# A change to a kernel

A Trainium2 kernel in raw Bass for eight cores. Each change is traced through the code before it is run; then its result is given, and at the end why.

## The inputs

From the reference program:

~~~python
kernel_name = 'mk_flamingo_gated_d2_seqx_r4_15be9a'
~~~

The reference program's inputs, by name, type and shape, before any split over the cores:

~~~text
x: float32 [8, 256, 512]
fside_S2_0: float32 [256]
ctx_2048: float32 [8, 256, 512]
g_xattn: float32 [2]
g_ffn: float32 [2]
L0_xattn_k: float32 [32, 512]
L0_ffn_router_w: float32 [512, 16]
L0_ffn_router_b: float32 [16]
L0_ffn_expert_w: float32 [512, 512]
L0_ffn_expert_b: float32 [512]
L1_xattn_Wq: float32 [512, 512]
L1_xattn_bq: float32 [512]
L1_xattn_Wkv: float32 [512, 1024]
L1_xattn_bkv: float32 [1024]
L1_xattn_Wp: float32 [512, 512]
L1_xattn_bp: float32 [512]
L1_ffn_weight: float32 [512, 512]
L1_ffn_bias: float32 [512]
~~~

## The kernel

This version passes the check below. Parts that the changes do not touch are left out, as marked.

~~~python
from contextlib import ExitStack
import numpy as np
import concourse.bass as bass
from concourse import mybir
ALU = mybir.AluOpType
ACT = mybir.ActivationFunctionType
AX = mybir.AxisListType
F32 = mybir.dt.float32
F32R = mybir.dt.float32r
BF16 = mybir.dt.bfloat16
FP16 = mybir.dt.float16
I32 = mybir.dt.int32
I16 = mybir.dt.int16
P = 128
BATCH, SEQ, D = 8, 256, 512
# ... lines 16 to 18 left out
NQ = SEQ // P
NC = D // P
# ... lines 21 to 26 left out
HEADS, HD = 16, 32
GROUP = 4
# ... lines 29 to 41 left out
def allocate(nc, ctx):
# ... lines 43 to 46 left out
    def place(first, tiles=1):
# ... lines 48 to 61 left out
    m.ident = sb("ident", [P, P])
# ... lines 63 to 71 left out
    m.gates = sb("gates", [P, 4])
# ... lines 73 to 87 left out
    m.psum = ctx.enter_context(nc.psum_tensor("psum", [P, 8, 512], F32))
# ... lines 89 to 111 left out
    m.pT = b[:, 2048:4096].bitcast(BF16).rearrange("p (u n) -> p u n", u=2)
    m.w_p, m.w_f = (b[:, i * 2048:(i + 1) * 2048].rearrange("p (c n) -> p c n", c=NC) for i in (2, 3))
# ... lines 114 to 118 left out
    m.cn, m.x3 = after_keys[0:2]
    small = sb("small", [P, P])[:]
    m.sums, m.row_scale, m.q_amax, m.q_inv, m.q_scale = (small[:, i * HEADS:(i + 1) * HEADS] for i in range(5))
    m.ln_query, m.ln_last = small[:, 96:106], small[:, 117:122]
    m.least, m.bias, m.f_scale, m.ln_consts = small[:, 106:110], small[:, 110:112], small[:, 112:113], small[:, 113:117]
# ... lines 124 to 158 left out
    m.o, m.oT = flat[:, 0:D], flat[:, D:2 * D]
# ... lines 160 to 170 left out
def load_and_transpose(nc, m, io, sem):
# ... lines 172 to 212 left out
    ps = m.psum
# ... lines 214 to 216 left out
    with nc.Block() as block:
        @block.sync
        def _(sp):
# ... lines 220 to 253 left out
        def _(dve):
# ... lines 255 to 299 left out
        def _(pool):
# ... lines 301 to 319 left out
        def _(pe):
# ... lines 321 to 357 left out
        def _(act):
# ... lines 359 to 388 left out
def convolve(nc, m, io, sem):
# ... lines 390 to 414 left out
    with nc.Block() as block:
        @block.sync
        def _(sp):
# ... lines 418 to 425 left out
        def _(act):
# ... lines 427 to 437 left out
        def _(pool):
# ... lines 439 to 455 left out
        def _(pe):
# ... lines 457 to 480 left out
        def _(dve):
# ... lines 482 to 496 left out
            def finish():
# ... lines 498 to 500 left out
                for n in range(NC):
# ... lines 502 to 505 left out
                    nc.vector.tensor_tensor(z, y, turned(g)[:, cbs].unsqueeze(2).to_broadcast([P, CHUNK, GW, GW]), ALU.mult).then_inc(last_gated, 1)
                    dve.wait_ge(last_gated, n + 1)
                    nc.vector.tensor_reduce(out[:, cbs, g, :], z, AX.X, ALU.add).then_inc(mixed, 1)
# ... lines 509 to 516 left out
            def mix(g):
                dve.wait_ge(gated, g + 1)
                nc.vector.tensor_reduce(out[:, :, g, :], four(m.z), AX.X, ALU.add).then_inc(mixed, 1)
# ... lines 520 to 527 left out
def mix_route_and_project(nc, m, io, sem):
# ... lines 529 to 577 left out
    ps = m.psum
    mixT, cT = by_tile(m.mixT), by_tile(m.cT)
    flat = m.scores.rearrange("p t e -> p (t e)")
    heads = [P, HEADS, HD]
# ... lines 582 to 592 left out
    VALUE_BEATS, BEATS = 2 * NT, 4 * NT
# ... lines 594 to 605 left out
    SCALED_THERE = [t for t in range(NT) if t not in SCALED_HERE]
    FIRST_BESIDE = NT - 2 - len(SCALED_THERE)
    ROUND = [VALUE_BEATS + 7 + 2 * (FIRST_BESIDE + max(SCALED_THERE.index(t) for t in (2 * g, 2 * g + 1) if t in SCALED_THERE)) for g in range(NT // 2)]
# ... lines 609 to 612 left out
    def by_head(t):
        return t.rearrange("p (h d) -> p h d", h=HEADS)
# ... lines 615 to 619 left out
        step, rest = divmod(2 * (b - SCORES) + half, SPACING)
# ... lines 621 to 625 left out
    def round_values(dve, g):
        dve.wait_ge(v_rows_ready, 1)
        tiles = (2 * g, 2 * g + 1)
        for t in tiles:
            if t in SCALED_HERE:
                nc.vector.tensor_tensor(m.values[:, t, :], m.values[:, t, :], m.v_top[:], ALU.mult).then_inc(scaled_here, 1)
        for t in tiles:
            if t in SCALED_HERE:
                dve.wait_ge(scaled_here, SCALED_HERE.index(t) + 1)
            else:
                dve.wait_ge(scaled_there, SCALED_THERE.index(t) + 1)
            if t:
                dve.wait_ge(v_rounded, t)
            nc.vector.tensor_scalar(m.v_int[t], m.values[:, t, :], MAGIC, MAGIC, ALU.add, ALU.subtract).then_inc(v_rounded, 1)
    programs = Core()
    def sync(sp):
        sp.dma_start(m.values_bias, io["L1_xattn_bkv"][D:2 * D].partition_broadcast(P)).then_inc(values_bias_loaded, 16)
        sp.dma_start(m.k_bias_given, io["L1_xattn_bkv"][0:D].partition_broadcast(3)).then_inc(k_bias_loaded, 16)
        sp.dma_start(m.raw, io["L1_ffn_weight"].rearrange("(c p) n -> p c n", p=P)).then_inc(weight_loaded, 16)
        sp.wait_ge(normed, NT - NQ)
        sp.wait_ge(staged, NT)
        sp.dma_start(m.w_e, io["L0_ffn_expert_w"].rearrange("(c p) n -> p c n", p=P)).then_inc(m.experts_loaded, 16)
        sp.dma_start(m.b_e, io["L0_ffn_expert_b"].unsqueeze(0)).then_inc(m.experts_loaded, 16)
# ... lines 649 to 652 left out
        sp.dma_start(m.b_q, io["L1_xattn_bq"].unsqueeze(0)).then_inc(query_loaded, 16)
        sp.wait_ge(keys_done, NT)
        sp.dma_start(m.w_p, io["L1_xattn_Wp"].rearrange("(c p) n -> p c n", p=P)).then_inc(later_loaded, 16)
    def gpsimd(pool, tail):
# ... lines 657 to 662 left out
        def split_bias(given, rest, parts, loaded, step):
# ... lines 664 to 666 left out
            nc.gpsimd.tensor_tensor(rest, given, parts[0], ALU.subtract).then_inc(step, 1)
# ... lines 668 to 670 left out
            nc.gpsimd.tensor_tensor(rest, rest, parts[1], ALU.subtract).then_inc(step, 1)
# ... lines 672 to 679 left out
        def split(t):
            k, parts = by_head(m.k_work[t % K_BUFFERS]), m.k_parts[:, t % 2]
            pool.wait_ge(k_high, 2 * t + 1)
            nc.gpsimd.tensor_tensor(k, k, parts[:, :, 0, :], ALU.subtract).then_inc(k_rest, 1)
# ... lines 684 to 686 left out
            nc.gpsimd.tensor_tensor(parts[:, :, 2, :], k, parts[:, :, 1, :], ALU.subtract).then_inc(k_rest, 1)
        split_bias(m.k_bias_given, m.k_bias_rest, m.k_bias_parts, k_bias_loaded, k_bias_step)
        for b in range(END):
# ... lines 690 to 693 left out
            if b == SOFTMAX:
                pool.wait_ge(normed, NT - NQ)
# ... lines 696 to 829 left out
    def vector(dve, tail):
# ... lines 831 to 835 left out
        def add_mixed(r):
            dve.wait_ge(mixT_back, r + 1)
            nc.vector.scalar_tensor_tensor(m.x[:, r, :], TURNED[r % TURNS], m.gates[:, 0:1], m.x[:, r, :],
                                           ALU.mult, ALU.add).then_inc(mix_added, 1)
# ... lines 840 to 842 left out
        def aggregate(tiles, counted):
# ... lines 844 to 847 left out
            nc.vector.tensor_scalar(m.var_eps[:, tiles.start:tiles.stop], m.mean_var[:, tiles.start:tiles.stop, 1],
                                    LN_EPS, None, ALU.add).then_inc(norm_stats, 1)
        def normalise(i):
# ... lines 851 to 854 left out
            nc.vector.tensor_scalar(m.norm_stage[:, i % 4, :], m.x[:, r, :], m.mean_var[:, r, 0:1],
                                    m.rstd[:, r, :], ALU.subtract, ALU.mult).then_inc(normed, 1)
        def softmax():
# ... lines 858 to 860 left out
            nc.vector.tensor_tensor(m.scores, LOGITS, m.router_b[:].unsqueeze(1).to_broadcast(shape), ALU.add).then_inc(logits_taken, 1)
# ... lines 862 to 864 left out
            nc.vector.tensor_tensor(m.scores, m.scores, top.unsqueeze(2).to_broadcast(shape), ALU.subtract).then_inc(route_step, 1)
            dve.wait_ge(exp_done, 1)
            nc.vector.tensor_reduce(whole, m.scores, AX.X, ALU.add).then_inc(route_step, 1)
            dve.wait_ge(route_step, 3)
            nc.vector.reciprocal(top, whole).then_inc(route_step, 1)
            dve.wait_ge(route_step, 4)
            nc.vector.tensor_tensor(m.scores, m.scores, top.unsqueeze(2).to_broadcast(shape), ALU.mult).then_inc(route_step, 1)
# ... lines 872 to 880 left out
        def decide(step):
            cand = m.cand[:, step % 2, 3:4].to_broadcast([P, 4])
            dve.wait_ge(total_done, step + 1)
            nc.vector.tensor_scalar(m.reached[:], TOTAL, CAP - 0.5, None, ALU.is_ge, ALU.add, accum_out=m.digit[:]).then_inc(digit_step, 1)
# ... lines 885 to 894 left out
        def choose():
            dve.wait_ge(cand_ready, STEPS + 1)
            nc.vector.tensor_scalar(eq, st, tau, None, ALU.is_equal).then_inc(choose_step, 1)
            nc.vector.tensor_scalar(ch, st, tau, None, ALU.is_gt, ALU.add, accum_out=m.count[:, 1:2]).then_inc(choose_step, 1)
            dve.wait_ge(choose_step, 2)
            nc.vector.tensor_reduce(m.count[:, 2:4], m.equal, AX.X, ALU.add).then_inc(choose_step, 1)
            for half in range(2):
                nc.vector.tensor_tensor_scan(m.rank[:, half, :], m.ones[:], m.equal[:, half, :], 0.0, ALU.mult, ALU.add).then_inc(choose_step, 1)
        def admit():
            room = m.count[:, 4:5]
            dve.wait_ge(choose_pe, 1)
            nc.vector.tensor_scalar(room, COUNTS[:, 0:1], -1.0, float(CAP), ALU.mult, ALU.add).then_inc(choose_step, 1)
            dve.wait_ge(choose_step, 6)
            nc.vector.tensor_scalar(m.count[:, 5:7], EARLIER, room, -1.0, ALU.subtract, ALU.mult).then_inc(choose_step, 1)
# ... lines 909 to 913 left out
            nc.vector.tensor_tensor(m.chosen, m.chosen, m.rank, ALU.add).then_inc(choose_step, 1)
            dve.wait_ge(choose_step, 10)
            nc.vector.tensor_tensor(m.chosen, m.chosen, m.scoresT, ALU.mult).then_inc(choose_step, 1)
        def weigh_tokens():
            dve.wait_ge(choose_pe, 2)
            nc.vector.tensor_scalar(m.token_w[:, :, 0], WEIGHTS, m.gates[:, 2:3], None, ALU.mult).then_inc(choose_step, 1)
            dve.wait_ge(choose_step, 12)
        def ternary(part):
            total, guarded, inverse = (m.tmp16[:, 2 * NT + i:2 * NT + i + 1] for i in range(3))
            if part == 0:
                dve.wait_ge(weight_loaded, 16)
                nc.vector.tensor_reduce(total, m.raw, AX.XY, ALU.add, apply_absolute_value=True).then_inc(tern, 1)
            if part == 1:
                dve.wait_ge(tern_pe, 1)
                nc.vector.tensor_scalar(m.ternary_scale[:], SUM, 1.0 / (D * D), None, ALU.mult).then_inc(tern, 1)
                dve.wait_ge(tern, 2)
                nc.vector.tensor_scalar(guarded, m.ternary_scale[:], 1e-10, None, ALU.add).then_inc(tern, 1)
                dve.wait_ge(tern, 3)
                nc.vector.reciprocal(inverse, guarded).then_inc(tern, 1)
                dve.wait_ge(tern, 4)
                nc.vector.tensor_scalar(m.quant, m.raw, inverse, MAGIC, ALU.mult, ALU.add).then_inc(tern, 1)
            if part == 2:
                dve.wait_ge(tern, 5)
                nc.vector.tensor_scalar(m.raw, m.quant, MAGIC, 1.0, ALU.subtract, ALU.min).then_inc(tern, 1)
# ... lines 938 to 940 left out
        def scale_keys(t):
            dve.wait_ge(keys_done, t + 1)
            nc.vector.tensor_reduce(amax[t % 2], by_head(KEYS[:, t % 2, :]), AX.X, ALU.max, apply_absolute_value=True).then_inc(k_scale_step, 1)
# ... lines 944 to 948 left out
            nc.vector.reciprocal(k_inv[t % 2], k_scale[t % 2]).then_inc(k_scale_step, 1)
        def round_keys(t):
            k_int = by_head(m.k_int[:, t % 2, :])
            dve.wait_ge(k_scale_step, 3 * t + 3)
            nc.vector.tensor_tensor(k_int, by_head(KEYS[:, t % 2, :]), over_head(k_inv[t % 2]), ALU.mult).then_inc(keys_scaled, 1)
# ... lines 954 to 956 left out
            nc.vector.tensor_tensor(by_head(m.k_work[t % K_BUFFERS]), k_int, over_head(k_scale[t % 2]), ALU.mult).then_inc(k_rescaled, 1)
        def split_last():
# ... lines 959 to 963 left out
            nc.vector.tensor_tensor(k, k, parts[:, :, 0, :], ALU.subtract).then_inc(last_step, 1)
# ... lines 965 to 967 left out
            nc.vector.tensor_tensor(parts[:, :, 2, :], k, parts[:, :, 1, :], ALU.subtract).then_inc(last_step, 1)
        def take_values(t):
            dve.wait_ge(values_done, t + 1)
            nc.vector.tensor_tensor(m.values[:, t, :], VALUES[:, t % 2, :], m.values_bias, ALU.add).then_inc(values_taken, 1)
# ... lines 972 to 975 left out
        def value_scales():
# ... lines 977 to 982 left out
            nc.vector.reciprocal(v_inv, v_scale).then_inc(v_amax_step, 1)
            dve.wait_ge(v_amax_step, 3)
            for c in range(NC):
                nc.vector.tensor_scalar(m.v_top[:, c * P:(c + 1) * P], m.ident[:], v_inv[:, c:c + 1], None, ALU.mult).then_inc(v_amax_step, 1)
# ... lines 987 to 989 left out
        for b in range(END):
# ... lines 991 to 1033 left out
                round_keys(key_turn(b) - 1)
            if b == BEATS + 1:
                split_last()
            if b == BEATS + 3:
                dve.wait_ge(keysT_done, SPARED + 1)
                nc.vector.tensor_copy(keys_of(SPARED), spare_kTb).then_inc(spared_taken, 1)
# ... lines 1040 to 1046 stand in the diff
            if r >= 2:
                act.wait_ge(mixT_back, r - 1)
            nc.scalar.copy(m.mix_stage[:, r % 2, :].rearrange("p (c k) -> p c k", c=NC), mixT[:, :, r, :]).then_inc(staged, 1)
        def take_magnitudes(t):
            act.wait_ge(values_taken, t + 1)
            if t >= 2:
                act.wait_ge(v_step, t)
            nc.scalar.activation(m.magnitudes[:, t % 2, :], m.values[:, t, :], ACT.Abs).then_inc(magnitudes_ready, 1)
        def take_normed(i):
            act.wait_ge(normT_done, i + 1)
            nc.scalar.copy(xT(i), TURNED[(NT + i) % TURNS]).then_inc(normT_taken, 1)
        def high(t):
# ... lines 1059 to 1061 left out
            nc.scalar.copy(m.k_parts[:, t % 2, :, 0, :], by_head(m.k_work[t % K_BUFFERS])).then_inc(k_high, 1)
        def middle(t):
            act.wait_ge(k_rest, 2 * t + 1)
            nc.scalar.copy(m.k_parts[:, t % 2, :, 1, :], by_head(m.k_work[t % K_BUFFERS])).then_inc(k_high, 1)
        def take_keys(t):
            act.wait_ge(keysT_done, t + 1)
            taken = HEADS // 2 if t == LAST else HEADS
            nc.scalar.copy(keys_of(t)[:, 0:taken, :], kTb[:, 0:taken, :]).then_inc(keysT_taken, 1)
        stage_mixed(0)
        stage_mixed(1)
        for b in range(END):
# ... lines 1073 to 1081 left out
            if b == SCORES + 1:
                for r in range(NQ):
                    act.wait_ge(experts_done, r + 1)
                    nc.scalar.copy(m.expert_rows[r], EXPERTS[:, r, :]).then_inc(m.experts_taken, 1)
            if b + 1 in REACH:
                take_magnitudes(REACH.index(b + 1))
            if b == RANGE + 6:
                act.wait_ge(v_pe, 2)
                nc.scalar.copy(m.v_top[:], ROWS).then_inc(v_rows_ready, 1)
# ... lines 1091 to 1098 left out
    programs.round_values, programs.ROUNDED = round_values, len(ROUND)
# ... lines 1100 to 1103 left out
def attend(nc, m, io, sem, before):
# ... lines 1105 to 1108 left out
    drained = sem("drained")
    bias_ready = sem("bias_ready")
    weighed = sem("weighed")
# ... lines 1112 to 1114 left out
    summed = sem("summed")
# ... lines 1116 to 1128 left out
    qT0_ready = sem("queries_low_ready")
    qT1_ready = sem("queries_high_ready")
    q_scale_ready = sem("query_scale_ready")
    low_scaled = sem("low_rows_scaled")
    high_scaled = sem("high_rows_scaled")
# ... lines 1134 to 1139 stand in the diff
    c_squares = sem("last_in_squares")
    c_moments = sem("last_in_moments")
    c_normed = sem("last_in_normed")
    c_turned = sem("last_in_turned")
    c_copied = sem("last_in_copied")
    f_done = sem("last_done")
    out_ready = sem("out_ready")
    end_step = sem("last_tile_step")
    end_rstd_ready = sem("last_tile_rstd_ready")
    stored = sem("stored")
    ps = m.psum
    S = [ps[:, 0:2, :].rearrange("p b n -> p (b n)"), ps[:, 2:4, :].rearrange("p b n -> p (b n)")]
    T = [ps[:, 4 + i, :].bitcast(FP16) for i in range(2)]
# ... lines 1153 to 1158 stand in the diff
    half = 2 * D
    WEIGH, BEATS = before.WEIGH, before.BEATS
    def wait(engine, semaphore, value):
        if not isinstance(value, int) or value > 0:
            engine.wait_ge(semaphore, value)
    def at(tile, number):
        return isinstance(tile, int) and tile == number
    def over_head(t):
        return t.unsqueeze(2).to_broadcast([P, HEADS, HD])
    def by_head(t):
        return t.rearrange("p (h d) -> p h d", h=HEADS)
    def stages(it, queries=(), projection=(), last=()):
        steps = {}
        edge = isinstance(it, int)
        for runs, table, tile in ((not edge or it + 1 < NQ, queries, it + 1),
                                  (not edge or it >= 1, projection, it - 1), (not edge or it >= 1, last, it - 1)):
# ... lines 1175 to 1178 left out
        for step, tile in steps.get(place, ()):
            step(tile)
    def run(engine, prologue, slots, epilogue):
        prologue()
        for it in range(NQ):
            slots(it)
        epilogue()
    with nc.Block() as block:
        @block.sync
        def _(sp):
            before.sync(sp)
            for e in range(NQ):
                sp.wait_ge(out_ready, e + 1)
                sp.dma_start(out_dram[e], m.x[:, e, :]).then_inc(stored, 16)
            sp.wait_ge(stored, 16 * NQ)
        @block.tensor
        def _(pe):
            def scores(it, h, u):
                n = HEADS * it + h
                tile, head = (it + 1, 0) if h == HEADS else (it, h)
                wait(pe, drained, 2 * n - 1 + u)
                if u == 0 and head == 0:
                    pe.wait_ge(qT0_ready, tile + 1)
                if u == 0 and head == HEADS // 2:
                    pe.wait_ge(qT1_ready, tile + 1)
                for j in range(2):
                    last = nc.tensor.matmul(S[u][:, j * D:(j + 1) * D], m.qT[head // (HEADS // 2)][:, head % (HEADS // 2), :],
                                            m.keysT[u][:, NC * j:NC * (j + 1), head, :], start=True, stop=True)
                last.then_inc(scores_done, 1)
            def turn(it, h):
                n = HEADS * it + h
                pe.wait_ge(weighed, n + 1)
                for i, emptied in enumerate((pT_first, pT_second)):
                    wait(pe, emptied, n)
# ... lines 1213 to 1217 left out
            def values(it, h):
                n = HEADS * it + h
                head = h % HEADS
                tile = it if 0 <= h < HEADS else it - 1
                pe.wait_ge(pT_first, n + 1)
                pe.wait_ge(pT_second, n + 1)
                if head == 0:
                    wait(pe, o_taken, tile)
                for j in range(NT):
                    last = nc.tensor.matmul(O[:, head * HD:(head + 1) * HD], m.pT[:, h % 2, j * P:(j + 1) * P],
                                            m.v_int[j][:, head * HD:(head + 1) * HD], start=(j == 0), stop=(j == NT - 1))
                last.then_inc(summed, 1)
            def turn_rows(src):
                for c in range(NC):
                    last = nc.tensor.transpose(MISC[:, c * P:(c + 1) * P], src[:, c * P:(c + 1) * P], m.ident[:])
                return last
            def layer(places, begin, src, weight, done, bias=None):
                def chunk(c):
                    def step(tile):
                        if c == 0:
                            begin(tile)
                        if c == 0 and bias is not None:
                            nc.tensor.matmul(MISC, m.ones[BIAS_ROW:BIAS_ROW + 1, :], bias, start=True, stop=False)
                        product = nc.tensor.matmul(MISC, src[:, c * P:(c + 1) * P], weight[:, c, :],
                                                   start=(c == 0 and bias is None), stop=(c == NC - 1))
                        if c == NC - 1:
                            product.then_inc(done, 1)
# ... lines 1245 to 1252 left out
            def turn_query_in(q):
                pe.wait_ge(b_normed, q + 1)
                wait(pe, qT1_ready, q)
# ... lines 1256 to 1258 left out
            def turn_attention(e):
                pe.wait_ge(o_taken, e + 1)
                if e + 2 <= NQ:
                    pe.wait_ge(qT1_ready, e + 2)
                else:
                    pe.wait_ge(out_ready, e)
                turn_rows(m.o).then_inc(o_turned, 1)
            def begin_projection(e):
# ... lines 1267 to 1272 stand in the diff
            def begin_last(f):
                pe.wait_ge(c_copied, f + 1)
            def turn_queries_low(q):
                pe.wait_ge(q_rounded, 3 * q + 3)
                for j in range(HEADS // 2):
# ... lines 1278 to 1281 left out
            projection = ((5, turn_attention), *layer((6, 6.5, 7, 7.5), begin_projection, m.oT, m.w_p, p_done))
            last = ((12, turn_last_in), *layer((13, 13.5, 14, 14.5), begin_last, m.oT, m.w_f, f_done))
            def prologue():
                turn_in, *chunks, turn_low = (lambda step=step: step(0) for _, step in queries)
                def first_scores():
                    pe.wait_ge(before.keysT_taken, NT // 2)
                    pe.wait_ge(before.keys_scaled, NT)
# ... lines 1289 to 1292 left out
                before.tensor(pe, {WEIGH + 5: [begin], WEIGH + 8: chunks[0:2], WEIGH + 9: chunks[2:4], WEIGH + 16: [turn_low],
                                   BEATS + 4: [first_scores]})
                pe.wait_ge(before.keysT_taken, NT - 1)
                pe.wait_ge(before.spared_taken, 2)
                scores(-1, HEADS, 1)
            def slots(it):
                steps = stages(it, queries, projection, last)
                first, final = at(it, 0), at(it, NQ - 1)
                for s in range(HEADS):
                    if not first or s >= 2:
# ... lines 1303 to 1308 left out
                    if first and s == 3:
                        pe.wait_ge(v_rounded, NT)
                    if not first or s >= 3:
                        values(it, s - 3)
                    if not final or s < HEADS - 1:
                        scores(it, s + 1, 1)
                    do(steps, s + 0.5)
# ... lines 1316 to 1326 stand in the diff
        @block.vector
        def _(dve):
            def drain(it, h):
                n = HEADS * it + h
                wait(dve, weighed, n - 1)
                if h == 0:
                    dve.wait_ge(q_scale_ready, it + 1)
                for u in range(2):
                    dve.wait_ge(scores_done, 2 * n + u + 1)
                    nc.vector.tensor_scalar(m.s_drained[:, h % 2, u * half:(u + 1) * half], S[u], m.q_scale[:, h:h + 1], None,
                                            ALU.mult, ALU.min, accum_out=m.least[:, 2 * (h % 2) + u:2 * (h % 2) + u + 1]).then_inc(drained, 1)
            def empty_second(it, h):
                n = HEADS * it + h
                dve.wait_ge(turned, 2 * n + 2)
                wait(dve, summed, n - 1)
                nc.vector.tensor_copy(m.pT[:, h % 2, half:2 * half], T[1].bitcast(I16)).then_inc(pT_second, 1)
            def shift(it, h):
                n = HEADS * it + h
                u = h % 2
                dve.wait_ge(drained, 2 * n + 2)
                nc.vector.tensor_scalar(m.bias[:, u:u + 1], m.least[:, 2 * u:2 * u + 1], m.least[:, 2 * u + 1:2 * u + 2], LN255,
                                        ALU.min, ALU.add).then_inc(bias_ready, 1)
            def add_experts(r):
                dve.wait_ge(m.experts_taken, r + 1)
                row = m.x[:, r, :]
                nc.vector.scalar_tensor_tensor(row, m.expert_rows[r], m.token_w[:, r, :], row, ALU.mult, ALU.add).then_inc(x2_ready, 1)
# ... lines 1353 to 1357 left out
                nc.vector.tensor_scalar(m.var_eps[:, r:r + 1], m.mean_var[:, r, 1:2], LN_EPS, None, ALU.add).then_inc(b_moments, 1)
            def norm_query_in(q):
# ... lines 1360 to 1363 left out
                nc.vector.tensor_scalar(m.xn, row, m.mean_var[:, q, 0:1], m.rstd[:, q, :], ALU.subtract, ALU.mult).then_inc(b_normed, 1)
                dve.wait_ge(b_normed, q + 1)
                dve.wait_ge(prepared, 1)
                nc.vector.tensor_tensor(row, row, m.b_p, ALU.add).then_inc(x2_kept, 1)
            def greatest_query(q):
                dve.wait_ge(q_done, q + 1)
                wait(dve, q_scale_ready, q)
                nc.vector.tensor_reduce(m.q_amax, by_head(MISC), AX.X, ALU.max, apply_absolute_value=True).then_inc(q_scale_step, 1)
# ... lines 1372 to 1374 left out
            def invert_scale(q):
                dve.wait_ge(q_scale_step, 3 * q + 2)
                nc.vector.reciprocal(m.q_inv, m.q_amax).then_inc(q_scale_step, 1)
            def next_scale(q):
                dve.wait_ge(q_scale_step, 3 * q + 3)
                wait(dve, drained, 2 * HEADS * q)
                nc.vector.tensor_scalar(m.q_scale, m.q_amax, -SCALE, None, ALU.mult).then_inc(q_scale_ready, 1)
            def scale_low(it):
                dve.wait_ge(weighed, HEADS * it + HEADS // 2)
                wait(dve, o_taken, it)
                nc.vector.reciprocal(m.row_scale[:, 0:HEADS // 2], m.sums[:, 0:HEADS // 2]).then_inc(low_scaled, 1)
            def scale_high(e):
                dve.wait_ge(weighed, HEADS * (e + 1))
                nc.vector.reciprocal(m.row_scale[:, HEADS // 2:], m.sums[:, HEADS // 2:]).then_inc(high_scaled, 1)
            def take_attention(e):
                dve.wait_ge(summed, HEADS * (e + 1))
                dve.wait_ge(low_scaled, e + 1)
# ... lines 1392 to 1422 stand in the diff
                nc.vector.tensor_scalar(m.b_p, m.b_p, m.gates[:, 1:2], None, ALU.mult)
                nc.vector.tensor_scalar(m.b_f, m.b_f, m.gates[:, 3:4], None, ALU.mult)
                nc.vector.tensor_tensor(m.f_scale, m.gates[:, 3:4], m.ternary_scale[:], ALU.mult).then_inc(prepared, 1)
            def round_first():
                dve.wait_ge(q_taken, 1)
                dve.wait_ge(q_scale_step, 3)
                nc.vector.tensor_tensor(by_head(m.q_work), by_head(m.q_work), over_head(m.q_inv), ALU.mult).then_inc(q_rounded, 1)
                dve.wait_ge(q_rounded, 1)
                nc.vector.tensor_scalar(m.q_work, m.q_work, MAGIC, None, ALU.add).then_inc(q_rounded, 1)
                dve.wait_ge(q_rounded, 2)
                nc.vector.tensor_scalar(m.q_int, by_head(m.q_work).unsqueeze(2).to_broadcast([P, HEADS, 3, HD]), MAGIC, None,
                                        ALU.subtract).then_inc(q_rounded, 1)
            def prologue():
                greatest, scale, invert, following = (lambda step=step: step(0) for _, step in queries)
                before.vector(dve, {WEIGH - 5: [prepare], WEIGH: [lambda: add_experts(0)], WEIGH + 3: [lambda: norm_query_in(0)],
                                    WEIGH + 11: [greatest, scale, invert],
                                    WEIGH + 14: [round_first, following], WEIGH + 2: [lambda: add_experts(1)], WEIGH + 10: [lambda: norm_query_in(1)]})
            def slots(it):
                steps = stages(it, queries, projection, last)
                first = at(it, 0)
# ... lines 1443 to 1448 stand in the diff
                    shift(it, s)
                    do(steps, s + 0.5)
# ... lines 1451 to 1460 stand in the diff
        @block.gpsimd
        def _(pool):
            def constant(column):
                return m.ln_consts[:, column:column + 1]
            def mean(ln, added, moments, tile):
                pool.wait_ge(added, tile + 1)
                nc.gpsimd.tensor_tensor(ln[1], ln[0], constant(0), ALU.mult).then_inc(moments, 1)
            def deviation(ln, squares, moments, tile):
# ... lines 1469 to 1471 left out
                nc.gpsimd.tensor_tensor(ln[3], ln[3], constant(2), ALU.add).then_inc(moments, 1)
                pool.wait_ge(moments, 4 * tile + 3)
                nc.gpsimd.tensor_tensor(ln[4], ln[3], m.minus_half[:, 0:1], ALU.pow).then_inc(moments, 1)
            def normalise(ln, dst, src, moments, normed, tile):
                pool.wait_ge(moments, 4 * tile + 4)
                nc.gpsimd.tensor_tensor(dst, src, ln[1].to_broadcast([P, D]), ALU.add).then_inc(normed, 1)
                pool.wait_ge(normed, 2 * tile + 1)
                nc.gpsimd.tensor_tensor(dst, dst, ln[4].to_broadcast([P, D]), ALU.mult).then_inc(normed, 1)
            def keep(src, bias, tile, kept):
                nc.gpsimd.tensor_tensor(src, src, bias, ALU.add).then_inc(kept, 1)
                pool.wait_ge(kept, 2 * tile + 1)
                nc.gpsimd.tensor_copy(m.x[:, tile, :], src).then_inc(kept, 1)
            def last_mean(f):
                mean(LN_LAST, x3_ready, c_moments, f)
            def last_deviation(f):
                deviation(LN_LAST, c_squares, c_moments, f)
            def norm_last_in(f):
                normalise(LN_LAST, m.cn, m.x3, c_moments, c_normed, f)
                keep(m.x3, m.b_f, f, x3_kept)
            def round_queries(q):
                pool.wait_ge(q_taken, q + 1)
                pool.wait_ge(q_scale_step, 3 * q + 3)
                nc.gpsimd.tensor_tensor(by_head(m.q_work), by_head(m.q_work), over_head(m.q_inv), ALU.mult).then_inc(q_rounded, 1)
                pool.wait_ge(q_rounded, 3 * q + 1)
                nc.gpsimd.tensor_tensor(m.q_work, m.q_work, constant(3).to_broadcast([P, D]), ALU.add).then_inc(q_rounded, 1)
                pool.wait_ge(q_rounded, 3 * q + 2)
                wait(pool, q1_turned, q)
                shape = [P, HEADS, 3, HD]
                nc.gpsimd.tensor_tensor(m.q_int, by_head(m.q_work).unsqueeze(2).to_broadcast(shape),
                                        constant(3).unsqueeze(2).unsqueeze(3).to_broadcast(shape), ALU.subtract).then_inc(q_rounded, 1)
            queries = ((10, round_queries),)
            projection = ((9, last_mean), (9.5, last_deviation), (10, norm_last_in))
            def constants():
                for column, value in enumerate((-1.0 / D, 1.0 / D, LN_EPS, MAGIC)):
# ... lines 1506 to 1509 left out
            def prologue():
                before.gpsimd(pool, {0: [constants], WEIGH + 1: [lambda: query_deviation(0)], WEIGH + 3: [lambda: query_deviation(1)]})
# ... lines 1512 to 1514 left out
                for c in range(NC):
                    nc.gpsimd.tensor_scalar(m.w_p[:, c, :], m.w_p[:, c, :], m.v_scale[:, c:c + 1], None, ALU.mult)
                nc.gpsimd.tensor_copy(m.w_f, m.ternary[:]).then_inc(prepared, 1)
            def slots(it):
                steps = stages(it, queries, projection)
                for s in range(HEADS):
# ... lines 1521 to 1527 stand in the diff
        def _(act):
            def weigh(it, h):
                n = HEADS * it + h
                head = h % HEADS
                tile = it if h >= 0 else it - 1
                act.wait_ge(bias_ready, n + 1)
                wait(act, turned, 2 * n - 2)
                if head == 0:
                    wait(act, low_scaled, tile)
                if head == HEADS // 2:
                    wait(act, high_scaled, tile)
                nc.scalar.activation(m.n_int[:, h % 2, :], m.s_drained[:, h % 2, :], ACT.Exp, bias=m.bias[:, h % 2:h % 2 + 1],
                                     scale=-1.0, accum_out=m.sums[:, head:head + 1]).then_inc(weighed, 1)
            def empty_first(it, h):
                n = HEADS * it + h
                act.wait_ge(turned, 2 * n + 1)
                wait(act, summed, n - 1)
                nc.scalar.copy(m.pT[:, h % 2, 0:half], T[0].bitcast(I16)).then_inc(pT_first, 1)
            def copy_query_in(q):
                act.wait_ge(b_turned, q + 1)
                nc.scalar.copy(m.xT, MISC).then_inc(b_copied, 1)
            def copy_queries(q):
                act.wait_ge(q_scale_step, 3 * q + 1)
                wait(act, q_rounded, 3 * q)
                nc.scalar.copy(m.q_work, MISC).then_inc(q_taken, 1)
            def copy_queries_low(q):
                act.wait_ge(q0_turned, q + 1)
                wait(act, drained, 2 * HEADS * q - HEADS)
                nc.scalar.copy(m.qT[0], Q_MISC).then_inc(qT0_ready, 1)
            def copy_queries_high(it):
                act.wait_ge(q1_turned, it + 1)
                wait(act, drained, 2 * HEADS * it)
                nc.scalar.copy(m.qT[1], Q_MISC).then_inc(qT1_ready, 1)
            def copy_attention(e):
# ... lines 1562 to 1567 stand in the diff
                nc.scalar.copy(m.oT, MISC).then_inc(c_copied, 1)
            def row_squares(ln, row, tile, spare, squares, moments):
                act.wait_ge(moments, 4 * tile + 1)
                nc.scalar.activation(spare, row, ACT.Square, bias=ln[1], accum_out=ln[2]).then_inc(squares, 1)
            def last_squares(f):
                wait(act, c_turned, f)
                row_squares(LN_LAST, m.x3, f, m.cn, c_squares, c_moments)
            queries = ((6.25, copy_query_in), (9.25, copy_queries), (14.25, copy_queries_low))
            projection = ((5.5, copy_attention), (9, last_squares))
            last = ((12.5, copy_last_in),)
            def prologue():
                copy_in, take, copy_low = (lambda step=step: step(0) for _, step in queries)
                before.scalar(act, {WEIGH + 6: [copy_in], WEIGH + 12: [take], WEIGH + 17: [copy_low]})
            def slots(it):
                steps = stages(it, queries, projection, last)
                first = at(it, 0)
                for s in range(HEADS):
                    do(steps, s)
                    if not first or s >= 1:
                        weigh(it, s - 1)
# ... lines 1588 to 1601 stand in the diff
    with ExitStack() as ctx:
        def sem(name):
            return ctx.enter_context(nc.semaphore(name))
        m = allocate(nc, ctx)
        with ExitStack() as first:
            m.same_group = first.enter_context(nc.sbuf_tensor("sb_same_group", [P, P], F32))
            allocate_windows(nc, m, first)
            load_and_transpose(nc, m, io, sem)
            allocate_parts(nc, m, first)
# ... lines 1611 to 1615 left out
def shape_constants(core):
# ... lines 1617 to 1619 left out
    tiles = np.array([b * NQ + s for b in batch_order(core) for s in range(NQ)]).reshape(2, NT // 2)
    place = tiles[:, p // NE]
    same = p[:, None] % NE == p[None, :] % NE
    earlier = same[:, None, None, :] & (place.T[:, :, None, None] < place[None, None, :, :])
# ... lines 1624 to 1646 left out
    for core in range(CORES):
# ... lines 1648 to 1659 left out
~~~

## The check

Each version is built for the chip and then run in the instruction-level simulator with its race detector on. The run must end, and the outputs must be finite and agree with the reference within bounds. A version can fail by a data race, a semaphore race, a deadlock, NaN or inf, wrong values, a read of memory that it has not written, or a refusal by the build. The simulator fills memory that was never written with NaN and refuses most reads of bytes that still belong to an earlier tile.

## Change 1, to the kernel above

~~~diff
--- before.py
+++ after.py
@@ -1040,7 +1040,7 @@
             if b == BEATS + 5:
                 dve.wait_ge(keysT_done, NT)
                 nc.vector.tensor_copy(keys_of(LAST)[:, HEADS // 2:, :], kTb[:, HEADS // 2:, :]).then_inc(spared_taken, 1)
-            if b in ROUND:
+            if b in ROUND[:-1]:
                 round_values(dve, ROUND.index(b))
     def scalar(act, tail):
         def stage_mixed(r):
@@ -1134,6 +1134,10 @@
     o_taken = sem("attention_taken")
     o_turned = sem("attention_turned")
     o_copied = sem("attention_copied")
+    part_scaled = sem("last_tile_rows_scaled")
+    chunks_taken = sem("last_tile_chunks_taken")
+    chunks_turned = sem("last_tile_chunks_turned")
+    chunks_copied = sem("last_tile_chunks_copied")
     p_done = sem("projection_done")
     x3_ready = sem("x3_ready")
     x3_kept = sem("x3_kept")
@@ -1153,6 +1157,9 @@
     O, MISC = ps[:, 6, :], ps[:, 7, :]
     Q_MISC = MISC[0:3 * HD].bitcast(BF16).rearrange("p (h k) -> p h k", h=HEADS // 2)
     END_STATS, END_MOMENTS, END_VARIANCE, END_RSTD = (m.ln_query[:, at:at + n] for at, n in ((0, 6), (6, 2), (8, 1), (9, 1)))
+    AHEAD = HEADS - GROUP
+    LAST_TILE = NQ - 1
+    PROJECTED = ps[:, 0, :]
     LN_LAST = [m.ln_last[:, i:i + 1] for i in range(5)]
     out_dram = io["out"].rearrange("(s p) d -> s p d", p=P)
     LN255 = float(np.log(AMAX))
@@ -1267,6 +1274,24 @@
                 pe.wait_ge(o_copied, e + 1)
                 if at(e, 0):
                     pe.wait_ge(prepared, 2)
+            def turn_chunks():
+                pe.wait_ge(chunks_taken, 1)
+                pe.wait_ge(out_ready, LAST_TILE)
+                for c in range(NC - 1):
+                    last = nc.tensor.transpose(MISC[:, c * P:(c + 1) * P], m.o[:, c * P:(c + 1) * P], m.ident[:])
+                last.then_inc(chunks_turned, 1)
+            def turn_last_chunk():
+                pe.wait_ge(o_taken, LAST_TILE + 1)
+                nc.tensor.transpose(MISC[:, (NC - 1) * P:], m.o[:, (NC - 1) * P:], m.ident[:]).then_inc(o_turned, 1)
+            def project_chunk(c):
+                if c == 0:
+                    pe.wait_ge(drained, 2 * NQ * HEADS)
+                    pe.wait_ge(chunks_copied, 1)
+                if c == NC - 1:
+                    pe.wait_ge(o_copied, LAST_TILE + 1)
+                product = nc.tensor.matmul(PROJECTED, m.oT[:, c * P:(c + 1) * P], m.w_p[:, c, :], start=(c == 0), stop=(c == NC - 1))
+                if c == NC - 1:
+                    product.then_inc(p_done, 1)
             def turn_last_in(f):
                 pe.wait_ge(c_normed, 2 * f + 2)
                 turn_rows(m.cn).then_inc(c_turned, 1)
@@ -1316,11 +1341,15 @@
             def epilogue():
                 turn(NQ, -2)
                 values(NQ, -3)
+                turn_chunks()
+                project_chunk(0)
                 turn(NQ, -1)
+                project_chunk(1)
                 values(NQ, -2)
+                project_chunk(2)
                 values(NQ, -1)
-                for _, step in projection:
-                    step(NQ - 1)
+                turn_last_chunk()
+                project_chunk(NC - 1)
                 for _, step in last:
                     step(NQ - 1)
             run(pe, prologue, slots, epilogue)
@@ -1392,31 +1421,58 @@
                 dve.wait_ge(high_scaled, e + 1)
                 wait(dve, o_turned, e)
                 nc.vector.tensor_tensor(by_head(m.o), by_head(O), over_head(m.row_scale), ALU.mult).then_inc(o_taken, 1)
+            def take_chunks():
+                heads, columns = slice(0, AHEAD), slice(0, AHEAD * HD)
+                dve.wait_ge(weighed, HEADS * LAST_TILE + AHEAD)
+                nc.vector.reciprocal(m.row_scale[:, HEADS // 2:AHEAD], m.sums[:, HEADS // 2:AHEAD]).then_inc(part_scaled, 1)
+                dve.wait_ge(summed, HEADS * LAST_TILE + AHEAD)
+                dve.wait_ge(low_scaled, LAST_TILE + 1)
+                dve.wait_ge(part_scaled, 1)
+                wait(dve, o_turned, LAST_TILE)
+                nc.vector.tensor_tensor(by_head(m.o)[:, heads], by_head(O)[:, heads],
+                                        m.row_scale[:, heads].unsqueeze(2).to_broadcast([P, AHEAD, HD]), ALU.mult).then_inc(chunks_taken, 1)
+            def copy_chunks():
+                columns = slice(0, AHEAD * HD)
+                dve.wait_ge(chunks_turned, 1)
+                wait(dve, f_done, LAST_TILE)
+                nc.vector.tensor_copy(m.oT[:, columns], MISC[:, columns]).then_inc(chunks_copied, 1)
+            def take_last_chunk():
+                heads = slice(AHEAD, HEADS)
+                dve.wait_ge(weighed, HEADS * NQ)
+                nc.vector.reciprocal(m.row_scale[:, heads], m.sums[:, heads]).then_inc(part_scaled, 1)
+                dve.wait_ge(summed, HEADS * NQ)
+                dve.wait_ge(part_scaled, 2)
+                nc.vector.tensor_tensor(by_head(m.o)[:, heads], by_head(O)[:, heads],
+                                        m.row_scale[:, heads].unsqueeze(2).to_broadcast([P, GROUP, HD]), ALU.mult).then_inc(o_taken, 1)
             def add_projection(e):
                 dve.wait_ge(p_done, e + 1)
                 dve.wait_ge(x2_kept, e + 1)
                 wait(dve, x3_kept, 2 * e)
-                nc.vector.scalar_tensor_tensor(m.x3, MISC, m.gates[:, 1:2], m.x[:, e, :], ALU.mult, ALU.add,
+                nc.vector.scalar_tensor_tensor(m.x3, PROJECTED if at(e, LAST_TILE) else MISC, m.gates[:, 1:2], m.x[:, e, :], ALU.mult, ALU.add,
                                                accum_out=LN_LAST[0]).then_inc(x3_ready, 1)
             def finish(f):
                 dve.wait_ge(f_done, f + 1)
                 dve.wait_ge(x3_kept, 2 * f + 2)
-                nc.vector.scalar_tensor_tensor(m.x[:, f, :], MISC, m.f_scale, m.x[:, f, :], ALU.mult, ALU.add).then_inc(out_ready, 1)
+                nc.vector.scalar_tensor_tensor(m.x[:, f, :], MISC, END_VARIANCE if at(f, LAST_TILE) else m.f_scale, m.x[:, f, :], ALU.mult, ALU.add).then_inc(out_ready, 1)
             queries = ((9, greatest_query), (9.25, scale_query), (9.5, invert_scale), (15.5, next_scale))
             projection = ((1.5, scale_high), (3.5, take_attention), (8.25, add_projection))
             last = ((15.25, finish),)
             def norm_last_tile():
                 f = NQ - 1
                 dve.wait_ge(x3_ready, f + 1)
+                nc.vector.tensor_scalar(LN_LAST[1], LN_LAST[0], 1.0 / D, None, ALU.mult).then_inc(end_step, 1)
+                dve.wait_ge(end_step, 1)
+                wait(dve, c_turned, f)
+                nc.vector.tensor_scalar(m.cn, m.x3, LN_LAST[1], None, ALU.subtract).then_inc(c_normed, 2)
                 nc.vector.bn_stats(END_STATS, m.x3).then_inc(end_step, 1)
-                dve.wait_ge(end_step, 1)
+                dve.wait_ge(end_step, 2)
                 nc.vector.bn_aggr(END_MOMENTS, END_STATS).then_inc(end_step, 1)
-                dve.wait_ge(end_step, 2)
+                dve.wait_ge(end_step, 3)
                 nc.vector.tensor_scalar(END_VARIANCE, END_MOMENTS[:, 1:2], LN_EPS, None, ALU.add).then_inc(end_step, 1)
                 nc.vector.tensor_tensor(m.x[:, f, :], m.x3, m.b_f, ALU.add).then_inc(x3_kept, 2)
                 dve.wait_ge(end_rstd_ready, 1)
-                wait(dve, c_turned, f)
-                nc.vector.tensor_scalar(m.cn, m.x3, END_MOMENTS[:, 0:1], END_RSTD, ALU.subtract, ALU.mult).then_inc(c_normed, 2)
+                nc.vector.tensor_tensor(END_VARIANCE, m.f_scale, END_RSTD, ALU.mult).then_inc(end_step, 1)
+                dve.wait_ge(end_step, 5)
             def prepare():
                 dve.wait_ge(m.query_loaded, 64)
                 dve.wait_ge(before.tern, 7)
@@ -1443,6 +1499,8 @@
                 for s in range(HEADS):
                     do(steps, s)
                     drain(it, s)
+                    if first and s == 1:
+                        before.round_values(dve, before.ROUNDED - 1)
                     do(steps, s + 0.25)
                     if not first or s >= 2:
                         empty_second(it, s - 2)
@@ -1451,10 +1509,12 @@
                     if s == 10:
                         scale_low(it)
             def epilogue():
+                take_chunks()
                 empty_second(NQ, -2)
+                copy_chunks()
                 empty_second(NQ, -1)
-                for _, step in projection:
-                    step(NQ - 1)
+                take_last_chunk()
+                add_projection(NQ - 1)
                 norm_last_tile()
                 finish(NQ - 1)
             run(dve, prologue, slots, epilogue)
@@ -1521,7 +1581,7 @@
                     do(steps, s)
                     do(steps, s + 0.5)
             def epilogue():
-                pool.wait_ge(end_step, 3)
+                pool.wait_ge(end_step, 4)
                 nc.gpsimd.tensor_tensor(END_RSTD, END_VARIANCE, m.minus_half[:, 0:1], ALU.pow).then_inc(end_rstd_ready, 1)
             run(pool, prologue, slots, epilogue)
         @block.scalar
@@ -1562,6 +1622,9 @@
                 act.wait_ge(o_turned, e + 1)
                 wait(act, f_done, e)
                 nc.scalar.copy(m.oT, MISC).then_inc(o_copied, 1)
+            def copy_last_chunk():
+                act.wait_ge(o_turned, LAST_TILE + 1)
+                nc.scalar.copy(m.oT[:, (NC - 1) * P:], MISC[:, (NC - 1) * P:]).then_inc(o_copied, 1)
             def copy_last_in(f):
                 act.wait_ge(c_turned, f + 1)
                 act.wait_ge(p_done, f + 1)
@@ -1588,14 +1651,14 @@
                     do(steps, s + 0.25)
                     if not first or s >= 2:
                         empty_first(it, s - 2)
-                    if s == 0:
+                    if s == (1 if first else 0):
                         copy_queries_high(it)
                     do(steps, s + 0.5)
             def epilogue():
                 weigh(NQ, -1)
                 empty_first(NQ, -2)
                 empty_first(NQ, -1)
-                copy_attention(NQ - 1)
+                copy_last_chunk()
                 copy_last_in(NQ - 1)
             run(act, prologue, slots, epilogue)
 def build(nc, io):
~~~

### Trace

1. The diff in order.
 - `if b in ROUND[:-1]`: the last pair of value tiles is no longer rounded in the beats.
 - Four new semaphores: part_scaled, chunks_taken, chunks_turned, chunks_copied.
 - AHEAD = 16-4 = 12, LAST_TILE = 1, PROJECTED = PSUM bank 0.
 - PE: turn_chunks (MISC, bank 7, columns 0:384), turn_last_chunk (384:512), project_chunk (bank 0), and a new epilogue order.
 - DVE: take_chunks and take_last_chunk read O (bank 6) into m.o; copy_chunks moves MISC to m.oT; add_projection reads PROJECTED for tile 1; finish scales tile 1 by END_VARIANCE.
 - DVE norm_last_tile: cn is centred only, with rstd folded into END_VARIANCE; end_step goes up to 5.
 - DVE slots: round_values of the last pair at first tile, s == 1.
 - Pool waits end_step 4. ACT: copy_last_chunk, and copy_queries_high at s == 1 for tile 0.

2. Rounding. `before.round_values(dve, before.ROUNDED - 1)` covers tiles NT-2 and NT-1, after drain(0,1). Its waits are v_rows_ready, scaled_here or scaled_there, and v_rounded t, all fed by earlier work. PE has `pe.wait_ge(v_rounded, NT)` at s == 3 before values(0,0), so the first reader is held. Does s_drained overlay m.values? The allocation lines are left out; nothing printed shows an overlap.

3. copy_queries_high at s == 1 in tile 0 sits after weigh(0,0). That weigh needs bias_ready 1, hence drain(0,0), which needs no high queries. PE needs qT1_ready 1 only at head 8 and in the later turn_query_in. No printed cycle arises; the PE slot's turn of the high queries is left out.

4. Does the epilogue deadlock? Numbers with n = 16*it+h.
 - PE: turn(n=30), values(n=29), turn_chunks, project 0, turn(31), project 1, values(30), project 2, values(31), last chunk, project 3.
 - DVE: take_chunks needs weighed 28, summed 28, low_scaled 2 (s == 10) and o_turned 1, all from the slots. It gives chunks_taken 1.
 - PE turn_chunks then also needs out_ready 1, from finish(0) at 15.25. It gives chunks_turned.
 - DVE empty_second(30) needs turned 62 and summed 29, then copy_chunks needs f_done 1. It gives chunks_copied, so project 0 goes on.
 - ACT weigh(31) needs turned 60; empty_first(30) needs turned 61. PE turn(31) needs weighed 32 and both pT counts at 31: met.
 - empty_second(31) follows copy_chunks; values(31) needs pT_second 32: met. take_last_chunk needs summed 32. Then o_taken 2, o_turned 2, o_copied 2, p_done 2.
 No cycle.

5. The removed waits. The last tile no longer runs scale_high, so high_scaled stays at 1; ACT's waits on it ask for tile number at most 1. begin_projection's `o_copied` wait for tile 1 is replaced in project_chunk(3). The `prepared` wait was for tile 0 only. Closed.

6. Bank 0 for the projection: S[0] covers banks 0 and 1. `pe.wait_ge(drained, 2 * NQ * HEADS)` is 64, the total of 32 heads times two drains, and no score matmul follows. start at c == 0 clears bank 0 only; interleaved groups are in banks 4 to 6 and do not touch it. DVE reads PROJECTED after p_done 2. Closed.

7. MISC and oT. copy_chunks rewrites oT[0:384]; its previous readers, the matmuls of projection(0) and of the last layer of tile 0, are covered by f_done 1 on PE. turn_last_chunk writes bank 7 after PE waited chunks_copied, so DVE has finished its read. ACT reads columns 384:512 after o_turned 2. turn_last_in comes after o_copied 2 on PE. Bank 7 is never shared by two engines here.

8. Norm. LN_LAST[0] is the row sum (accum_out with add; the Pool multiplies it by -1/D for the other tile). Times 1/D gives the mean, subtracted. LN_LAST[1] was last read for tile 0 by ACT and Pool; add_projection(1) waited x3_kept 2, past both. cn is rewritten after c_turned 1. end_step: mean 1, stats 2, aggr 3, variance 4, product 5. Pool's 4 falls after the variance, and the overwrite of END_VARIANCE follows end_rstd_ready. The last matmul is linear in cn, so scaling rows by f_scale*rstd afterwards is the same value. `.then_inc(c_normed, 2)` takes 2 to 4 = 2f+2. Closed.

9. Bank 6, the new partial read. `dve.wait_ge(summed, HEADS * LAST_TILE + AHEAD)` is 28: heads 0 to 11 of tile 1 are complete. DVE then reads `by_head(O)[:, heads]`, columns 0:384 of bank 6, all partitions. Bytes are final, since heads 12 to 15 write columns 384:512. But what keeps PE out of bank 6 during the read?
 - values(it=1, h=12), n=28, is the last of the slots: it needs pT_first and pT_second at 29. DVE gave pT_second 29 at s == 14.
 - values(NQ,-3), n=29, head 13, writes columns 416:448. It needs pT counts 30. DVE gave pT_second 30 at s == 15, before take_chunks. Its `o_taken` wait is for head 0 only.
 - turn(30) before it needs weighed 31 and pT 30, neither dependent on take_chunks.
 - PE's first wait on chunks_taken is in turn_chunks, after values(NQ,-3).
 So heads 12 and 13 write bank 6 with no order against the DVE read.

10. Does timing separate them? After pT_second 30 the DVE has shift(1,15), a small reciprocal and then 384 PSUM elements; PE has turn(30), then NT small matmuls of head 13. Both start from about the same event and neither waits for the other, so overlap is natural. Summed 29 or 30 is awaited nowhere in take_chunks.

11. Is disjoint-column access enough? The Trainium skill's PSUM page says a TensorE write with a VectorE read in one bank and one 32-partition quadrant collides even on disjoint columns, and that order must be kept by bank and quadrant. All 128 partitions are used by both sides, so every quadrant is shared. The old take_attention waited for all 16 heads (summed 32 for tile 1), with the next tile's head 0 held by o_taken, so bank 6 was never shared.

12. take_last_chunk waits for summed 32, so its read of bank 6 is clean. Heads 14 and 15 come after chunks_taken on PE. Only heads 12 and 13 are exposed.

13. Weighing. Counts, deadlock, arithmetic and bank 7 hold. The one fault on printed lines is the unordered pair in bank 6: DVE take_chunks against PE values of n=28 and n=29. The bytes are disjoint, so only a check by bank sees it, which leaves some chance of a pass. The forecast is a PSUM bank conflict reported as a data race.

Verdict before the run: it fails with a data race (chance of passing: 41 in 100).

### Result

The version failed with a data race.

~~~text
PsumBankConflict: PSUM bank conflict (core 0): DVE READ(psum) and the earlier PE WRITE(psum) both use PSUM bank 6, partitions 0-31, and nothing orders them: the earlier instruction is PE instruction #2900 and engine DVE is only synchronized with PE instructions through #2858.
Prior Instruction I-4746 :  PE Matmult out=[dt.float32@psum_set+3488:[[4096, 128], [1, 32]]] in=[dt.bfloat16@sb_region_c_set+5024:[[16384, 128], [1, 32]], dt.bfloat16@sb_region_b_set+7296:[[16384, 128], [1, 128]]] start_tensor_calc=False stop_tensor_calc=False tile_size=(128, 128) tile_position=(0, 0) 
Current Instruction I-5907 : DVE TensorTensor wait:S[attention_turned]>=1 out=[dt.float32@sb_choice_set:[[1024, 128], [1, 384]]] in=[dt.float32@psum_set+3072:[[4096, 128], [1, 384]], dt.float32@sb_small_set+16:[[128, 128], [1, 12], [0, 32]]] op=AluOpType.mult  update:S[last_tile_chunks_taken]++1
~~~

## Trying a fix

Step 9 found this: PE #2900 writes offset 3488, which is 3072 plus 13 * 32, so head 13, `values(NQ, -3)`; I-5907 is the read in `take_chunks`. The read must wait for `summed` 30, the last bank 6 write before `turn_chunks` waits for `chunks_taken`.

~~~diff
--- before.py
+++ after.py
@@ -1426,5 +1426,5 @@
                 dve.wait_ge(weighed, HEADS * LAST_TILE + AHEAD)
                 nc.vector.reciprocal(m.row_scale[:, HEADS // 2:AHEAD], m.sums[:, HEADS // 2:AHEAD]).then_inc(part_scaled, 1)
-                dve.wait_ge(summed, HEADS * LAST_TILE + AHEAD)
+                dve.wait_ge(summed, HEADS * NQ - 2)
                 dve.wait_ge(low_scaled, LAST_TILE + 1)
                 dve.wait_ge(part_scaled, 1)
~~~

Count 30 puts heads 12 and 13 before the read, and `chunks_taken` holds head 14 behind it. No cycle arises: head 13 needs both pT counts at 30, and `turn(NQ, -2)` needs `weighed` 31, all supplied by the slots before `take_chunks`. The wait in `take_last_chunk` is already for 32. Faults in later epilogue steps or wrong values from left-out overlays remain possible, but none shows in the printed lines. Chance of passing: 88 in 100.

The patched version passed the check.

The pass confirms that `summed` 30 closes the pair in bank 6. It cures the fault without surplus order: both late heads come before the read, and `chunks_taken` holds heads 14 and 15. Given up is the overlap of the read with heads 12 and 13; the rest of the change stays. The printed lines show no other place to mend. The patched version was not run on a chip.

## Why change 1 failed

The rule is from the Trainium skill's PSUM page: TensorE and VectorE must be ordered by bank and quadrant, even on disjoint columns. Before the change, `take_attention` waited for all 16 heads, and `o_taken` held the next tile's head 0, so no value matmul could meet the read. A chip's results would be harmed if the two overlapped in time: that page measures a collision error and wrong reads.

The trace in hindsight. The forecast before the run was right. Step 9 decided it, asking what keeps the PE out of bank 6 during the partial read; step 11 supplied the bank-and-quadrant rule. The message does not name head 12, which likely stood open too; the patched version's wait covers it.

Step 6 is false in "interleaved groups are in banks 4 to 6": `turn_last_chunk` writes bank 7 between chunks 2 and 3, so 4 to 7. The conclusion about bank 0 holds.

Step 2 left the overlay of s_drained and m.values open, and step 3 the slot of the high queries. Both rest on left-out lines; the patched version keeps both changes and passes. Step 10's overlap is an estimate, not timed.

To carry over. When a change lets VectorE or ScalarE read part of a PSUM bank early, check that every later TensorE write into that bank and quadrant is ordered after the read and every earlier one before it, even when the columns are disjoint.
